# A change to a kernel

A Trainium2 kernel in raw Bass. Each change is traced through the code before it is run; then its result is given, and at the end why.

## The inputs

From the reference program:

~~~python
kernel_name = 'mk_prb_d1_jaxref_r8_487780'
_drawn_inputs = setup_inputs
def setup_inputs(seed: int=0):
    np.random.seed(seed)
    _w = jnp.asarray
    def _L0_attn_setup():
        import jax, jax.numpy as jnp
        import numpy as np
        B, S, H = (2, 1024, 128)
        NUM_HEADS = 16
        HEAD_DIM = H // NUM_HEADS
        KERNEL = 7
        DILATION = 1
        SCALE = 1.0 / np.sqrt(HEAD_DIM)
        key = jax.random.key(seed)
        ks = jax.random.split(key, 9)
        init = 0.02
        return {'hidden_states': jax.random.normal(ks[0], (B, S, H), dtype=jnp.float32), 'w_q': jax.random.normal(ks[1], (H, H), dtype=jnp.float32) * init, 'b_q': jnp.zeros((H,), dtype=jnp.float32), 'w_k': jax.random.normal(ks[2], (H, H), dtype=jnp.float32) * init, 'b_k': jnp.zeros((H,), dtype=jnp.float32), 'w_v': jax.random.normal(ks[3], (H, H), dtype=jnp.float32) * init, 'b_v': jnp.zeros((H,), dtype=jnp.float32), 'w_o': jax.random.normal(ks[4], (H, H), dtype=jnp.float32) * init, 'b_o': jnp.zeros((H,), dtype=jnp.float32)}
    _L0_attn_in = _L0_attn_setup()
    def _L0_ffn_setup():
        import jax, jax.numpy as jnp
        import numpy as np
        E = 8
        K = 2
        R = 64
        ALPHA = 128.0
        SCALING = ALPHA / R
        key = jax.random.key(seed)
        k0, k1, k2, k3 = jax.random.split(key, 4)
        B, S, D = (4, 512, 128)
        x = jax.random.normal(k0, (B, S, D), jnp.float32)
        Wg = jax.random.normal(k1, (E, D), jnp.float32) * 0.02
        bg = jnp.zeros((E,), jnp.float32)
        W1 = jax.random.normal(k2, (E, R, D), jnp.float32) * (1.0 / np.sqrt(D))
        W2 = jax.random.normal(k3, (E, D, R), jnp.float32) * 0.02
        return {'x': x, 'Wg': Wg, 'bg': bg, 'W1': W1, 'W2': W2}
    _L0_ffn_in = _L0_ffn_setup()
    _d = {'L0_attn_hidden_states': _L0_attn_in['hidden_states'], 'L0_attn_w_q': _L0_attn_in['w_q'], 'L0_attn_b_q': _L0_attn_in['b_q'], 'L0_attn_w_k': _L0_attn_in['w_k'], 'L0_attn_b_k': _L0_attn_in['b_k'], 'L0_attn_w_v': _L0_attn_in['w_v'], 'L0_attn_b_v': _L0_attn_in['b_v'], 'L0_attn_w_o': _L0_attn_in['w_o'], 'L0_attn_b_o': _L0_attn_in['b_o'], 'L0_ffn_Wg': _L0_ffn_in['Wg'], 'L0_ffn_bg': _L0_ffn_in['bg'], 'L0_ffn_W1': _L0_ffn_in['W1'], 'L0_ffn_W2': _L0_ffn_in['W2']}
    _x0 = _d['L0_attn_hidden_states']
    _d['L0_attn_hidden_states'] = jax.random.normal(jax.random.fold_in(jax.random.key(seed), 1), (16, 512, 128), dtype=_x0.dtype)
    del _x0
    return _d
def setup_inputs(seed=0):
    import zlib
    import numpy as np
    out = dict(_drawn_inputs(seed))
    spreads = {'L0_attn_b_q': (0.0, 0.8),
     'L0_attn_b_k': (0.0, 0.8),
     'L0_attn_b_v': (0.0, 0.333),
     'L0_attn_b_o': (0.0, 0.1),
     'L0_ffn_bg': (0.0, 0.1)}
    factors = {'L0_attn_w_q': 8.0, 'L0_attn_w_k': 8.0, 'L0_attn_w_v': 2.969}
    for name, (base, spread) in spreads.items():
        noise = np.random.default_rng([zlib.crc32(name.encode()), seed]).standard_normal(out[name].shape)
        drawn = base * np.exp(spread * noise) if base else spread * noise
        out[name] = jnp.asarray(drawn.astype(out[name].dtype))
    for name, factor in factors.items():
        out[name] = (out[name] * factor).astype(out[name].dtype)
    return out
~~~

## The kernel

This version passes the check below. Parts that the changes do not touch are left out, as marked.

~~~python
import numpy as np
import concourse.bass as bass
from concourse import mybir
from contextlib import ExitStack
BATCH, SEQ, DIM = 16, 512, 128
HEADS, HEAD_DIM = 16, 8
WINDOW, REACH = 7, 3
EXPERTS, RANK = 8, 64
SCALING = 128.0 / RANK
SCALE = HEAD_DIM ** -0.5
EPS = 1e-5
P = 128
TOKENS = BATCH * SEQ
PER = TOKENS // P
PARTS = SEQ // PER
HALO = 2 * REACH
SLOTS = PER + HALO
GROUP = 8
GROUPS = PER // GROUP
HALF = GROUP // 2
V0 = 2 * GROUP
K0 = V0 + 2 * GROUP + REACH
PLACES = K0 + SLOTS
HD = HALF * DIM
WH = WINDOW * HEADS
HW = HALF * HEADS
CHUNKS = EXPERTS * RANK // P
PER_CHUNK = P // RANK
GW = GROUP * EXPERTS
C_IDENT = 0
C_TIE = C_IDENT + P
C_EDGE = C_TIE + GW
C_NORM = C_EDGE + 2
NORM_CONSTANTS = (DIM / 4, 1 / DIM, EPS, -0.5)
C_KEEP = C_NORM + GROUP * len(NORM_CONSTANTS)
C_SEL = C_KEEP
C_ONES = C_SEL + CHUNKS * P
C_ALL = C_ONES + P
NEVER = -1e30
TAKEN = -3e38
W_ALL = 3 * DIM + EXPERTS
B_PROJ = W_ALL - DIM
B_ALL = B_PROJ + DIM
NORM_STEPS = 10
TOP_FIRST, TOP_STEPS = 12, 17
def constants():
    c = np.zeros((P, C_ALL), np.float32)
    c[:, C_IDENT:C_IDENT + P] = np.eye(P)
    c[:, C_TIE:C_TIE + GW] = np.tile(np.arange(EXPERTS, 0, -1), GROUP)
# ... lines 50 to 59 left out
    return c
def past(n, least):
    return not isinstance(n, int) or n >= least
def projected(n, j):
    return HALO + n * GROUP + j + 1
def attention_and_experts(nc, x, w_proj, b_proj, bv, wo, bo, w1, w2, const, out):
    f32, f32r = mybir.dt.float32, mybir.dt.float32r
    ALU, ACT, AX = mybir.AluOpType, mybir.ActivationFunctionType, mybir.AxisListType.X
# ... lines 68 to 70 left out
    with ExitStack() as ctx:
        def sb(name, shape, dt=f32):
            return ctx.enter_context(nc.sbuf_tensor(name, shape, dt))
        def pb(name):
            return ctx.enter_context(nc.psum_tensor(name, [P, 512], f32))
        def sem(name):
            return ctx.enter_context(nc.semaphore(name))
        X = sb("X", [P, PER, DIM])
        KV = sb("KV", [P, PLACES, DIM])
        KV_end = sb("KV_end", [P, 2, REACH, DIM])
# ... lines 81 to 96 left out
        prod = [sb(f"prod{h}", [P, WINDOW, HD]) for h in range(2)]
        sc = [sb(f"sc{h}", [P, WINDOW, HW]) for h in range(2)]
        smax = [sb(f"smax{h}", [P, HW]) for h in range(2)]
        ssum = [sb(f"ssum{h}", [P, HW]) for h in range(2)]
        srec = [sb(f"srec{h}", [P, HW]) for h in range(2)]
        scT = sb("scT", [P, HD])
        oT_sb = [sb(f"oT_sb{h}", [P, HD]) for h in range(2)]
        hid = sb("hid", [P, 2 * CHUNKS, HD])
        hidg = sb("hidg", [P, 2 * CHUNKS, HD])
        logit = sb("logit", [P, GROUP, EXPERTS])
        g_top = sb("g_top", [P, 4, GROUP])
        g_dif = sb("g_dif", [P, GW])
# ... lines 109 to 111 left out
        g_exp = sb("g_exp", [P, GW])
# ... lines 113 to 126 left out
        XH = early(P, HALO, DIM)
# ... lines 128 to 134 left out
        front = [pb("front0"), pb("front1")]
        gbank = [pb("gbank0"), pb("gbank1")]
        chain = [pb("chain0"), pb("chain1")]
        ybank = [pb("ybank0"), pb("ybank1")]
        ident = const_sb[:, C_IDENT:C_IDENT + P]
        tie = const_sb[:, C_TIE:C_TIE + GW]
        edge = [const_sb[:, C_EDGE:C_EDGE + 1], const_sb[:, C_EDGE + 1:C_EDGE + 2]]
# ... lines 142 to 160 left out
        s_xlo = sem("s_xlo")
        s_qkv = sem("s_qkv")
        s_qkv_sb = sem("s_qkv_sb")
        s_top = sem("s_top")
        s_gexp = sem("s_gexp")
        s_gate = sem("s_gate")
# ... lines 167 to 170 left out
        s_hid = sem("s_hid")
        s_hidg = sem("s_hidg")
        s_qk = sem("s_qk")
        s_scT = sem("s_scT")
        s_scT_sb = sem("s_scT_sb")
# ... lines 176 to 178 left out
        s_dif = sem("s_dif")
# ... lines 180 to 183 left out
        s_pv = sem("s_pv")
# ... lines 185 to 187 left out
        s_y = sem("s_y")
        s_res = sem("s_res")
# ... lines 190 to 193 left out
        def spread(a, *dims):
            return bass.AP(a.tensor, a.offset, [list(a.ap[0]), *map(list, dims)])
# ... lines 196 to 216 left out
        def _(pool):
# ... lines 218 to 251 left out
            def probabilities(t, h):
                pool.wait_ge(s_rec, 2 * t + h + 1)
                nc.gpsimd.tensor_tensor(sc[h][:], sc[h][:],
                                        spread(srec[h][:, 0:1], [0, WINDOW], [1, HW]),
                                        ALU.mult).then_inc(s_prob, 1)
            def body(t, attend=True, ahead=True):
                if ahead:
                    scale_and_shift(t + 3, GROUP)
                if attend:
                    for h in range(2):
                        probabilities(t, h)
            scale_and_shift(0, HALO)
            scale_and_shift(1, GROUP)
            body(-1, attend=False)
            with pool.Fori(0, GROUPS - 2) as t:
                body(t)
            body(GROUPS - 2, ahead=False)
            body(GROUPS - 1, ahead=False)
        @block.scalar
        def _(act):
            act.dma_start(const_sb[:], const[:, 0:C_KEEP]).then_inc(s_const, 16)
# ... lines 273 to 281 left out
            def normalise(stage, row, count):
                act.wait_ge(s_norm, stage + 1)
                if past(stage, 1):
                    act.wait_ge(s_xT, 2 * stage)
                for j in range(count):
                    last = act.activation(xn[:, j, :], row(j), ACT.Identity,
                                          bias=shift[:, j:j + 1], scale=rstd[:, j:j + 1])
                last.then_inc(s_xn, 1)
            def group_normalise(n):
                normalise(n + 1, lambda j: X[:, bass.ds(n * GROUP + j, 1), :], GROUP)
            def high_part(stage, counts):
                for h, count in enumerate(counts):
                    act.wait_ge(s_xT, 2 * stage + h + 1)
                    act.activation(x_hi[:, h * HALF:h * HALF + count, :],
                                   front[h][:, 0:count * P], ACT.Copy).then_inc(s_xhi, 1)
            def halo_in():
                for j in range(HALO):
                    act.wait_ge(s_qkv, j + 1)
                    if j < REACH:
                        dst = spread(KV[:, V0 + j, 0:1], [(K0 - V0) * DIM, 2], [1, DIM])
                    else:
                        dst = KV_end[:, :, j - REACH, :]
                    act.activation(dst, front[j % 2][:, 0:2 * DIM].rearrange("p (c n) -> p c n", c=2),
                                   ACT.Copy).then_inc(s_qkv_sb, 1)
            def group_in(n):
                for j in range(GROUP):
                    act.wait_ge(s_qkv, projected(n, j))
                    if j == 0 and past(n, 2):
                        act.wait_ge(s_pv, 2 * n - 2)
                        act.wait_ge(s_qk, 2 * n - 2)
                    v = KV[:, bass.ds(n * GROUP + (V0 + REACH + j), 1), :]
                    act.activation(spread(v, [(K0 - V0) * DIM, 2], [1, DIM]),
                                   front[j % 2][:, 0:2 * DIM].rearrange("p (c n) -> p c n", c=2), ACT.Copy)
                    act.activation(KV[:, bass.ds(n * GROUP + j, 1), :],
                                   front[j % 2][:, 2 * DIM:3 * DIM], ACT.Copy)
                    if j == 0 and past(n, 1):
                        act.wait_ge(s_top, TOP_STEPS * (n - 1) + 2)
                    act.activation(logit[:, j, :], front[j % 2][:, 3 * DIM:W_ALL], ACT.Copy)\
                        .then_inc(s_qkv_sb, 1)
            def hidden(n, chunks):
                for i in chunks:
                    act.wait_ge(s_h, 2 * CHUNKS * n + i + 1)
                    if past(n, 1):
                        act.wait_ge(s_hidg, 2 * CHUNKS * (n - 1) + i + 1)
                    act.activation(hid[:, i, :], front[i % 2][:], ACT.Gelu).then_inc(s_hid, 1)
            def gates_in(n):
                if past(n, 1):
                    act.wait_ge(s_gb, 2 * CHUNKS * n)
                for h in range(2):
                    act.wait_ge(s_gT, 2 * n + h + 1)
                    act.activation(gT[0:2 * EXPERTS, h * HD:(h + 1) * HD],
                                   gbank[h][0:2 * EXPERTS, :], ACT.Copy).then_inc(s_gT_sb, 1)
            def exponentials(t, h):
                act.wait_ge(s_dif, 2 * t + h + 1)
                act.activation(sc[h][:], sc[h][:], ACT.Exp, scale=SCALE).then_inc(s_exp, 1)
            def attention_in(t, h):
                act.wait_ge(s_oT, 2 * t + h + 1)
                act.activation(oT_sb[h][:], chain[h][:], ACT.Copy).then_inc(s_oT_sb, 1)
            def body(t, attend=True, after=True, ahead=True):
                u = t + 1
                if after:
                    group_in(u)
                else:
                    act.wait_ge(s_pv, 2 * t)
                    act.wait_ge(s_qk, 2 * t)
                    end = spread(KV[:, V0 + REACH + PER, 0:1], [(K0 - V0) * DIM, 2], [1, REACH * DIM])
                    act.activation(end, KV_end[:].rearrange("p c j n -> p c (j n)"), ACT.Copy)\
                        .then_inc(s_qkv_sb, 1)
                if attend:
                    act.wait_ge(s_scT, t + 1)
                    act.activation(scT[0:WH, :], chain[0][0:WH, :], ACT.Copy).then_inc(s_scT_sb, 1)
                if after:
                    act.wait_ge(s_top, TOP_STEPS * u + 2)
                    if past(u, 1):
                        act.wait_ge(s_gate, u)
                    act.activation(g_exp[:], g_dif[:], ACT.Exp).then_inc(s_gexp, 1)
                if attend:
                    exponentials(t, 0)
                if ahead:
                    group_normalise(t + 2)
                if attend:
                    exponentials(t, 1)
                if after:
                    hidden(u, (0, 1))
                    gates_in(u)
                    hidden(u, range(2, 2 * CHUNKS))
                if attend:
                    attention_in(t, 0)
                if ahead:
                    high_part(t + 3, (HALF, HALF))
                if attend:
                    attention_in(t, 1)
            normalise(0, lambda j: XH[:, j, :], HALO)
            high_part(0, (HALF, HALO - HALF))
            group_normalise(0)
            halo_in()
            high_part(1, (HALF, HALF))
            body(-1, attend=False)
            with act.Fori(0, GROUPS - 2) as t:
                body(t)
            body(GROUPS - 2, ahead=False)
            body(GROUPS - 1, after=False, ahead=False)
        @block.vector
        def _(dve):
            nc.vector.memset(bias_r[:].bitcast(f32), 0.0).then_inc(s_zero, 1)
            nc.vector.memset(gT[:].bitcast(f32), 0.0).then_inc(s_zero, 1)
            def low_part(stage, counts):
                for h, count in enumerate(counts):
                    dve.wait_ge(s_xhi, 2 * stage + h + 1)
                    rows = slice(h * HALF, h * HALF + count)
                    nc.vector.tensor_tensor(x_lo[:, rows, :],
                                            front[h][:, 0:count * P].rearrange("p (j n) -> p j n", n=P),
                                            x_hi[:, rows, :].bitcast(f32), ALU.subtract).then_inc(s_xlo, 1)
            def statistics(stage, row, count):
                if past(stage, 1):
                    dve.wait_ge(s_norm, stage)
                for j in range(count):
                    last = nc.vector.bn_stats(st6[:, j, :], row(j))
                    yield
                last.then_inc(s_stat, 1)
            def group_statistics(n):
                dve.wait_ge(s_x, 16 * (n + 1))
                yield from statistics(n + 1, lambda j: X[:, bass.ds(n * GROUP + j, 1), :], GROUP)
# ... lines 405 to 429 left out
            def weigh(n):
# ... lines 431 to 446 left out
                nc.vector.tensor_tensor(gates[:, :, EXPERTS:2 * EXPERTS], by_token(g_sel2[:]),
                                        gates[:, :, 0:EXPERTS].bitcast(f32), ALU.subtract)\
                    .then_inc(s_gate, 1)
                assert step[0] == TOP_STEPS
            def products(t, h, last):
                if h == 0:
                    dve.wait_ge(s_qkv_sb, projected(t, GROUP - 1))
                else:
                    dve.wait_ge(s_qkv_sb, projected(t + 1, 0 if last else REACH - 1))
                if past(t, 1):
                    dve.wait_ge(s_oT, 2 * t + h - 1)
                slot = t * GROUP + h * HALF
                q = KV[:, bass.ds(slot, HALF), :]
                nc.vector.tensor_tensor(
                    spread(prod[h][:, 0, 0:1], [DIM, WINDOW], [WINDOW * DIM, HALF], [1, DIM]),
                    spread(q, [0, WINDOW], [DIM, HALF], [1, DIM]),
                    spread(windows(K0, slot), [DIM, WINDOW], [DIM, HALF], [1, DIM]),
                    ALU.mult).then_inc(s_qk, 1)
            def scores(t):
                dve.wait_ge(s_qk, 2 * t + 2)
                if past(t, 1):
                    dve.wait_ge(s_oT_sb, 2 * t)
                nc.vector.tensor_reduce(chain[1][:, 0:HALF * WH],
                                        spread(prod[1][:, 0, 0:1], [HEAD_DIM, HALF * WH], [1, HEAD_DIM]),
                                        AX, ALU.add).then_inc(s_score[1], 1)
            def less_maximum(t, h, first, last):
                dve.wait_ge(s_score[h], t + 1)
                s = chain[h][:, 0:HALF * WH]
                masks = []
                if first and h == 0:
                    masks = [(j, 0, REACH - j, 0) for j in range(REACH)]
                if last and h == 1:
                    masks = [(HALF - 1 - i, WINDOW - REACH + i, WINDOW, 1) for i in range(REACH)]
                for i, (j, a, b, side) in enumerate(masks):
                    part = s[:, j * WH + a * HEADS:j * WH + b * HEADS]
# ... lines 482 to 494 left out
            def total(t, h):
                dve.wait_ge(s_exp, 2 * t + h + 1)
                nc.vector.tensor_reduce(ssum[h][:], spread(sc[h][:, 0, 0:1], [1, HW], [HW, WINDOW]),
                                        AX, ALU.add).then_inc(s_sum, 1)
                dve.wait_ge(s_sum, 2 * t + h + 1)
                nc.vector.reciprocal(srec[h][:], ssum[h][:]).then_inc(s_rec, 1)
            def weighted(t, h):
                dve.wait_ge(s_prob, 2 * t + h + 1)
                nc.vector.tensor_tensor(
                    spread(prod[h][:, 0, 0:1], [HD, WINDOW], [HEAD_DIM, HW], [1, HEAD_DIM]),
                    spread(sc[h][:, 0, 0:1], [HW, WINDOW], [1, HW], [0, HEAD_DIM]),
                    spread(windows(V0, t * GROUP + h * HALF), [DIM, WINDOW], [HEAD_DIM, HW], [1, HEAD_DIM]),
                    ALU.mult).then_inc(s_pv, 1)
            def gate(n, pair):
                for i in (2 * pair, 2 * pair + 1):
                    dve.wait_ge(s_hid, 2 * CHUNKS * n + i + 1)
                    dve.wait_ge(s_gb, 2 * CHUNKS * n + i + 1)
                    if i % CHUNKS == 0 and past(n, 1):
                        dve.wait_ge(s_w2, 2 * (n - 1) + i // CHUNKS + 1)
                    nc.vector.tensor_tensor(hidg[:, i, :], hid[:, i, :], gbank[i % 2][:],
                                            ALU.mult).then_inc(s_hidg, 1)
            def result(t, h):
                dve.wait_ge(s_y, 2 * t + h + 1)
                xs = X[:, bass.ds(t * GROUP + h * HALF, HALF), :]
                nc.vector.tensor_tensor(xs, xs, ybank[h][:].rearrange("p (j n) -> p j n", j=HALF),
                                        ALU.add).then_inc(s_res, 1)
            def body(t, attend=True, after=True, ahead=True, first=False, last=False):
                if after:
                    low_part(t + 2, (HALF, HALF))
                if attend:
                    products(t, 0, last)
                    gate(t, 3)
                    if not first:
                        for h in range(2):
                            result(t - 1, h)
                    products(t, 1, last)
                rest = group_statistics(t + 2) if ahead else iter(())
                if after:
                    choose(t + 1, lambda: next(rest, None))
                for _ in rest:
                    pass
                if attend:
                    less_maximum(t, 0, first, last)
                    scores(t)
                    less_maximum(t, 1, first, last)
                    total(t, 0)
                if after:
                    weigh(t + 1)
                if attend:
                    total(t, 1)
                if after:
                    gate(t + 1, 0)
                if attend:
                    weighted(t, 0)
                if after:
                    gate(t + 1, 1)
                if attend:
                    weighted(t, 1)
                if after:
                    gate(t + 1, 2)
            prep = [0]
            def prepared(ins, wait=False):
                prep[0] += 1
                ins.then_inc(s_prep, 1)
                if wait:
                    dve.wait_ge(s_prep, prep[0])
# ... lines 561 to 579 left out
            low_part(0, (HALF, HALO - HALF))
            prepared(nc.vector.tensor_copy(bv_rep, spread(bv_col, [0, 64])))
            assert prep[0] == PREP_BV
            split(w1_hi[:], w1_lo[:], w1_raw, s_w1, 16)
            prepared(nc.vector.tensor_copy(sel_r[:], const_raw[:, 0:CHUNKS * P]))
            dve.wait_ge(s_bvo, 1)
            full = slice(B_PROJ, B_ALL)
            prepared(nc.vector.tensor_tensor(bias_raw[:, full], gbank[1][0:64, 0:DIM], bias_raw[:, full],
                                             ALU.add), wait=True)
            prepared(nc.vector.tensor_copy(bias_hi[:, full], bias_raw[:, full]), wait=True)
            prepared(nc.vector.tensor_copy(bias_r[0:1, full], bias_hi[0:1, full].bitcast(f32)))
            prepared(nc.vector.tensor_tensor(bias_r[32:33, full], bias_raw[32:33, full],
                                             bias_hi[32:33, full].bitcast(f32), ALU.subtract))
            assert prep[0] == PREP_ALL
            body(-1, attend=False)
            body(0, first=True)
            with dve.Fori(1, GROUPS - 2) as t:
                body(t)
            body(GROUPS - 2, ahead=False)
            body(GROUPS - 1, after=False, ahead=False, last=True)
            for h in range(2):
                result(GROUPS - 1, h)
        @block.tensor
        def _(pe):
            def transposes(stage, counts):
                pe.wait_ge(s_xn, stage + 1)
                for h, count in enumerate(counts):
                    if isinstance(stage, int) and stage == 1:
                        pe.wait_ge(s_qkv_sb, HALO - 1 + h)
                    elif past(stage, 2):
                        pe.wait_ge(s_hid, 2 * CHUNKS * (stage - 1) - 1 + h)
                    for j in range(count):
                        last = nc.tensor.transpose(front[h][:, j * P:(j + 1) * P],
                                                   xn[:, h * HALF + j, :], ident)
                    last.then_inc(s_xT, 1)
            def project(n, count, width):
                for j in range(count):
                    if j % HALF == 0:
                        pe.wait_ge(s_xlo, 2 * (n + 1) + (2 if j or count > HALF else 1))
                    if j >= 2:
                        pe.wait_ge(s_qkv_sb, projected(n, j - 2) if past(n, 0) else j - 1)
                    bank = front[j % 2]
                    nc.tensor.matmul(bank[:, DIM:width], ones_r[:], bias_r[:, 0:width - DIM],
                                     start=True, stop=False, skip_group_check=True)
                    for a, b in ((x_hi, wp_lo), (x_lo, wp_hi), (x_hi, wp_hi)):
                        last = nc.tensor.matmul(bank[:, 0:width], a[:, j, :], b[:, 0:width], start=False,
                                                stop=a is x_hi and b is wp_hi, skip_group_check=True)
                    last.then_inc(s_qkv, 1)
# ... lines 628 to 638 left out
            def scores(t):
                pe.wait_ge(s_scT_sb, t + 1)
                for j in range(HALF):
                    last = nc.tensor.transpose(chain[0][:, j * WH:(j + 1) * WH],
                                               scT[0:WH, j * P:(j + 1) * P], ident[0:WH, 0:WH])
                last.then_inc(s_score[0], 1)
            def experts_out(t, h):
                pe.wait_ge(s_hidg, 2 * CHUNKS * t + (h + 1) * CHUNKS)
                if past(t, 1):
                    pe.wait_ge(s_res, 2 * t + h - 1)
                nc.tensor.matmul(ybank[h][:], ones_r[:], spread(bias_r[:, B_PROJ:B_PROJ + 1], [0, HALF], [1, DIM]),
                                 start=True, stop=False, skip_group_check=True)
                for j in range(HALF):
                    for m in range(CHUNKS):
                        last = nc.tensor.matmul(ybank[h][:, j * DIM:(j + 1) * DIM],
                                                hidg[:, h * CHUNKS + m, j * P:(j + 1) * P],
                                                w2_sb[:, m, :],
                                                start=False, stop=False, skip_group_check=True)
                last.then_inc(s_w2, 1)
            def hidden(n, chunks):
                for i in chunks:
                    if i < 2:
                        pe.wait_ge(s_qkv_sb, projected(n, GROUP - 2 + i))
                    else:
                        pe.wait_ge(s_hid, 2 * CHUNKS * n + i - 1)
                    h, m = i // CHUNKS, i % CHUNKS
                    for a, b in ((w1_lo, x_hi), (w1_hi, x_lo), (w1_hi, x_hi)):
                        last = nc.tensor.matmul(front[i % 2][:], a[:, m * P:(m + 1) * P],
                                                b[:, h * HALF:(h + 1) * HALF, :],
                                                start=a is w1_lo, stop=a is w1_hi and b is x_hi)
                    last.then_inc(s_h, 1)
            def gates_T(n):
                pe.wait_ge(s_gate, n + 1)
                if past(n, 1):
                    pe.wait_ge(s_hidg, 2 * CHUNKS * n)
                for h in range(2):
                    for j in range(HALF):
                        last = nc.tensor.transpose(gbank[h][0:2 * EXPERTS, j * P:(j + 1) * P],
                                                   gates[:, h * HALF + j, :].bitcast(f32), ident)
                    last.then_inc(s_gT, 1)
            def gates_spread(n, pair):
                for i in (2 * pair, 2 * pair + 1):
                    h, m = i // CHUNKS, i % CHUNKS
                    if i < 2:
                        pe.wait_ge(s_gT_sb, 2 * n + 2)
                    else:
                        pe.wait_ge(s_hidg, 2 * CHUNKS * n + i - 1)
                    nc.tensor.matmul(gbank[i % 2][:], sel_r[:, m * P:(m + 1) * P],
                                     gT[:, h * HD:(h + 1) * HD], start=True, stop=True)\
                        .then_inc(s_gb, 1)
            def attention_out(t, h):
                pe.wait_ge(s_pv, 2 * t + h + 1)
                for j in range(HALF):
                    for k in range(WINDOW):
                        last = nc.tensor.matmul(chain[h][:, j * P:(j + 1) * P],
                                                prod[h][:, k, j * DIM:(j + 1) * DIM], ident,
                                                is_transpose=True, start=k == 0, stop=k == WINDOW - 1)
                last.then_inc(s_oT, 1)
            def project_out(t, h):
                pe.wait_ge(s_oT_sb, 2 * t + h + 1)
                for j in range(HALF):
                    last = nc.tensor.matmul(ybank[h][:, j * DIM:(j + 1) * DIM],
                                            oT_sb[h][:, j * P:(j + 1) * P], w_out[:],
                                            start=False, stop=True, skip_group_check=True)
                last.then_inc(s_y, 1)
            def body(t, attend=True, after=True, ahead=True):
                u = t + 1
                if after:
                    project(u, GROUP, W_ALL)
                if attend:
                    scores_T(t)
                    experts_out(t, 0)
                    scores(t)
                    experts_out(t, 1)
                if after:
                    hidden(u, (0, 1))
                    gates_T(u)
                    gates_spread(u, 0)
                    hidden(u, range(2, 2 * CHUNKS))
                    gates_spread(u, 1)
                if attend:
                    attention_out(t, 0)
                    project_out(t, 0)
                if after:
                    gates_spread(u, 2)
                if ahead:
                    transposes(t + 3, (HALF, HALF))
                if attend:
                    attention_out(t, 1)
                    project_out(t, 1)
                if after:
                    gates_spread(u, 3)
            pe.wait_ge(s_const, 16)
            transposes(0, (HALF, HALO - HALF))
            pe.wait_ge(s_prep, PREP_PROJ)
            project(-1, HALO, 2 * DIM)
            transposes(1, (HALF, HALF))
            pe.wait_ge(s_prep, PREP_BV)
            pe.wait_ge(s_w2in, 16 * 2)
            nc.tensor.matmul(gbank[1][0:64, 0:DIM], bv_rep, w_out[:], start=True, stop=True)\
                .then_inc(s_bvo, 1)
            pe.wait_ge(s_prep, PREP_ALL)
            body(-1, attend=False)
            body(0)
            with pe.Fori(1, GROUPS - 2) as t:
                body(t)
            body(GROUPS - 2, ahead=False)
            body(GROUPS - 1, after=False, ahead=False)
PREP_PROJ, PREP_BV, PREP_ALL = 6, 7, 14
def kernel(**inputs):
    import numpy as _np
# ... lines 750 to 769 left out
    args = [nc.dram_tensor(k, v.shape, _mybir.dt.from_np(v.dtype), kind="ExternalInput").ap()
            for k, v in arrays.items()]
    args.append(nc.dram_tensor("out_0_dram", (BATCH, SEQ, DIM), _mybir.dt.float32, kind="ExternalOutput").ap())
# ... lines 773 to 776 left out
~~~

## The check

Each version is built for the chip and then run in the instruction-level simulator with its race detector on. The run must end, and the outputs must be finite and agree with the reference within bounds. A version can fail by a data race, a semaphore race, a deadlock, NaN or inf, wrong values, a read of memory that it has not written, or a refusal by the build. The simulator fills memory that was never written with NaN and refuses most reads of bytes that still belong to an earlier tile. The race detector takes semaphore waits and drains, with what follows from them, as order. Queue order serves between TensorE's matmuls and transposes, except in the row-tile case below; on another engine it does not order a compute instruction's write after an earlier compute instruction's read, whatever the distance. It also counts as data races, when nothing orders them, two engines on one PSUM bank and 32-partition quadrant, reads included; two matmuls from different row tiles of one tiling mode into one bank and quadrant; and two Pool instructions in which different Q7 cores both read or both write the same 16 partitions, the cores being counted from each operand's start partition. A wait on an engine's compute instruction covers its earlier compute instructions. Most reads of SBUF or PSUM bytes last written under another tensor's name are refused, padding included.

## Change 1, to the kernel above

~~~diff
--- before.py
+++ after.py
@@ -18,8 +18,8 @@
 GROUP = 8
 GROUPS = PER // GROUP
 HALF = GROUP // 2
-V0 = 2 * GROUP
-K0 = V0 + 2 * GROUP + REACH
+V0 = 3 * GROUP
+K0 = V0 + 3 * GROUP + REACH
 PLACES = K0 + SLOTS
 HD = HALF * DIM
 WH = WINDOW * HEADS
@@ -60,6 +60,8 @@
     return c
 def past(n, least):
     return not isinstance(n, int) or n >= least
+def active(n):
+    return not isinstance(n, int) or 0 <= n < GROUPS
 def projected(n, j):
     return HALO + n * GROUP + j + 1
 def attention_and_experts(nc, x, w_proj, b_proj, bv, wo, bo, w1, w2, const, out):
@@ -97,8 +99,8 @@
         prod = [sb(f"prod{h}", [P, WINDOW, HD]) for h in range(2)]
         sc = [sb(f"sc{h}", [P, WINDOW, HW]) for h in range(2)]
         smax = [sb(f"smax{h}", [P, HW]) for h in range(2)]
+        srec = [sb(f"srec{h}", [P, HW]) for h in range(2)]
         ssum = [sb(f"ssum{h}", [P, HW]) for h in range(2)]
-        srec = [sb(f"srec{h}", [P, HW]) for h in range(2)]
         scT = sb("scT", [P, HD])
         oT_sb = [sb(f"oT_sb{h}", [P, HD]) for h in range(2)]
         hid = sb("hid", [P, 2 * CHUNKS, HD])
@@ -135,6 +137,7 @@
         front = [pb("front0"), pb("front1")]
         gbank = [pb("gbank0"), pb("gbank1")]
         chain = [pb("chain0"), pb("chain1")]
+        rounds = [front[0], front[1], chain[1]]
         ybank = [pb("ybank0"), pb("ybank1")]
         ident = const_sb[:, C_IDENT:C_IDENT + P]
         tie = const_sb[:, C_TIE:C_TIE + GW]
@@ -254,19 +257,20 @@
                 nc.gpsimd.tensor_tensor(sc[h][:], sc[h][:],
                                         spread(srec[h][:, 0:1], [0, WINDOW], [1, HW]),
                                         ALU.mult).then_inc(s_prob, 1)
-            def body(t, attend=True, ahead=True):
-                if ahead:
-                    scale_and_shift(t + 3, GROUP)
-                if attend:
+            def body(t):
+                if active(t + 3):
+                    scale_and_shift(t + 4, GROUP)
+                if active(t):
                     for h in range(2):
                         probabilities(t, h)
             scale_and_shift(0, HALO)
             scale_and_shift(1, GROUP)
-            body(-1, attend=False)
-            with pool.Fori(0, GROUPS - 2) as t:
-                body(t)
-            body(GROUPS - 2, ahead=False)
-            body(GROUPS - 1, ahead=False)
+            for t in (-2, -1, 0):
+                body(t)
+            with pool.Fori(1, GROUPS - 3) as t:
+                body(t)
+            for t in (GROUPS - 3, GROUPS - 2, GROUPS - 1):
+                body(t)
         @block.scalar
         def _(act):
             act.dma_start(const_sb[:], const[:, 0:C_KEEP]).then_inc(s_const, 16)
@@ -301,29 +305,29 @@
                         dst = spread(KV[:, V0 + j, 0:1], [(K0 - V0) * DIM, 2], [1, DIM])
                     else:
                         dst = KV_end[:, :, j - REACH, :]
-                    act.activation(dst, front[j % 2][:, 0:2 * DIM].rearrange("p (c n) -> p c n", c=2),
+                    act.activation(dst, rounds[j % 3][:, 0:2 * DIM].rearrange("p (c n) -> p c n", c=2),
                                    ACT.Copy).then_inc(s_qkv_sb, 1)
             def group_in(n):
                 for j in range(GROUP):
                     act.wait_ge(s_qkv, projected(n, j))
-                    if j == 0 and past(n, 2):
-                        act.wait_ge(s_pv, 2 * n - 2)
-                        act.wait_ge(s_qk, 2 * n - 2)
+                    if j == 0 and past(n, 3):
+                        act.wait_ge(s_pv, 2 * n - 4)
+                        act.wait_ge(s_qk, 2 * n - 4)
                     v = KV[:, bass.ds(n * GROUP + (V0 + REACH + j), 1), :]
                     act.activation(spread(v, [(K0 - V0) * DIM, 2], [1, DIM]),
-                                   front[j % 2][:, 0:2 * DIM].rearrange("p (c n) -> p c n", c=2), ACT.Copy)
+                                   rounds[j % 3][:, 0:2 * DIM].rearrange("p (c n) -> p c n", c=2), ACT.Copy)
                     act.activation(KV[:, bass.ds(n * GROUP + j, 1), :],
-                                   front[j % 2][:, 2 * DIM:3 * DIM], ACT.Copy)
+                                   rounds[j % 3][:, 2 * DIM:3 * DIM], ACT.Copy)
                     if j == 0 and past(n, 1):
                         act.wait_ge(s_top, TOP_STEPS * (n - 1) + 2)
-                    act.activation(logit[:, j, :], front[j % 2][:, 3 * DIM:W_ALL], ACT.Copy)\
+                    act.activation(logit[:, j, :], rounds[j % 3][:, 3 * DIM:W_ALL], ACT.Copy)\
                         .then_inc(s_qkv_sb, 1)
             def hidden(n, chunks):
                 for i in chunks:
                     act.wait_ge(s_h, 2 * CHUNKS * n + i + 1)
                     if past(n, 1):
                         act.wait_ge(s_hidg, 2 * CHUNKS * (n - 1) + i + 1)
-                    act.activation(hid[:, i, :], front[i % 2][:], ACT.Gelu).then_inc(s_hid, 1)
+                    act.activation(hid[:, i, :], rounds[i % 3][:], ACT.Gelu).then_inc(s_hid, 1)
             def gates_in(n):
                 if past(n, 1):
                     act.wait_ge(s_gb, 2 * CHUNKS * n)
@@ -337,50 +341,52 @@
             def attention_in(t, h):
                 act.wait_ge(s_oT, 2 * t + h + 1)
                 act.activation(oT_sb[h][:], chain[h][:], ACT.Copy).then_inc(s_oT_sb, 1)
-            def body(t, attend=True, after=True, ahead=True):
-                u = t + 1
-                if after:
-                    group_in(u)
-                else:
-                    act.wait_ge(s_pv, 2 * t)
-                    act.wait_ge(s_qk, 2 * t)
-                    end = spread(KV[:, V0 + REACH + PER, 0:1], [(K0 - V0) * DIM, 2], [1, REACH * DIM])
-                    act.activation(end, KV_end[:].rearrange("p c j n -> p c (j n)"), ACT.Copy)\
-                        .then_inc(s_qkv_sb, 1)
-                if attend:
-                    act.wait_ge(s_scT, t + 1)
-                    act.activation(scT[0:WH, :], chain[0][0:WH, :], ACT.Copy).then_inc(s_scT_sb, 1)
-                if after:
-                    act.wait_ge(s_top, TOP_STEPS * u + 2)
-                    if past(u, 1):
-                        act.wait_ge(s_gate, u)
-                    act.activation(g_exp[:], g_dif[:], ACT.Exp).then_inc(s_gexp, 1)
-                if attend:
-                    exponentials(t, 0)
-                if ahead:
+            def gate_exp(n):
+                act.wait_ge(s_top, TOP_STEPS * n + 2)
+                if past(n, 1):
+                    act.wait_ge(s_gate, n)
+                act.activation(g_exp[:], g_dif[:], ACT.Exp).then_inc(s_gexp, 1)
+            def scores_in(t):
+                act.wait_ge(s_scT, t + 1)
+                act.activation(scT[0:WH, :], chain[0][0:WH, :], ACT.Copy).then_inc(s_scT_sb, 1)
+            def halo_end_in():
+                act.wait_ge(s_qk, 2 * (GROUPS - 2))
+                end = spread(KV[:, V0 + REACH + PER, 0:1], [(K0 - V0) * DIM, 2], [1, REACH * DIM])
+                act.activation(end, KV_end[:].rearrange("p c j n -> p c (j n)"), ACT.Copy)\
+                    .then_inc(s_qkv_sb, 1)
+            def body(t):
+                if active(t + 1):
+                    gate_exp(t + 1)
+                if active(t) and past(t, 1):
+                    attention_in(t - 1, 1)
+                if active(t):
+                    scores_in(t)
+                if active(t + 2):
                     group_normalise(t + 2)
-                if attend:
-                    exponentials(t, 1)
-                if after:
-                    hidden(u, (0, 1))
-                    gates_in(u)
-                    hidden(u, range(2, 2 * CHUNKS))
-                if attend:
+                if active(t):
+                    for h in range(2):
+                        exponentials(t, h)
+                if active(t + 1):
+                    gates_in(t + 1)
+                    hidden(t + 1, range(2 * CHUNKS))
+                if active(t + 2):
+                    high_part(t + 3, (HALF, HALF))
+                if active(t):
                     attention_in(t, 0)
-                if ahead:
-                    high_part(t + 3, (HALF, HALF))
-                if attend:
-                    attention_in(t, 1)
+                if active(t + 2):
+                    group_in(t + 2)
+                elif t + 2 == GROUPS:
+                    halo_end_in()
             normalise(0, lambda j: XH[:, j, :], HALO)
             high_part(0, (HALF, HALO - HALF))
-            group_normalise(0)
             halo_in()
-            high_part(1, (HALF, HALF))
-            body(-1, attend=False)
-            with act.Fori(0, GROUPS - 2) as t:
-                body(t)
-            body(GROUPS - 2, ahead=False)
-            body(GROUPS - 1, after=False, ahead=False)
+            for t in (-2, -1, 0):
+                body(t)
+            with act.Fori(1, GROUPS - 3) as t:
+                body(t)
+            for t in (GROUPS - 3, GROUPS - 2, GROUPS - 1):
+                body(t)
+            attention_in(GROUPS - 1, 1)
         @block.vector
         def _(dve):
             nc.vector.memset(bias_r[:].bitcast(f32), 0.0).then_inc(s_zero, 1)
@@ -392,6 +398,11 @@
                     nc.vector.tensor_tensor(x_lo[:, rows, :],
                                             front[h][:, 0:count * P].rearrange("p (j n) -> p j n", n=P),
                                             x_hi[:, rows, :].bitcast(f32), ALU.subtract).then_inc(s_xlo, 1)
+            def result(t, h):
+                dve.wait_ge(s_y, 2 * t + h + 1)
+                xs = X[:, bass.ds(t * GROUP + h * HALF, HALF), :]
+                nc.vector.tensor_tensor(xs, xs, ybank[h][:].rearrange("p (j n) -> p j n", j=HALF),
+                                        ALU.add).then_inc(s_res, 1)
             def statistics(stage, row, count):
                 if past(stage, 1):
                     dve.wait_ge(s_norm, stage)
@@ -448,11 +459,11 @@
                                         gates[:, :, 0:EXPERTS].bitcast(f32), ALU.subtract)\
                     .then_inc(s_gate, 1)
                 assert step[0] == TOP_STEPS
-            def products(t, h, last):
+            def products(t, h):
                 if h == 0:
                     dve.wait_ge(s_qkv_sb, projected(t, GROUP - 1))
                 else:
-                    dve.wait_ge(s_qkv_sb, projected(t + 1, 0 if last else REACH - 1))
+                    dve.wait_ge(s_qkv_sb, projected(t + 1, REACH - 1 if active(t + 1) else 0))
                 if past(t, 1):
                     dve.wait_ge(s_oT, 2 * t + h - 1)
                 slot = t * GROUP + h * HALF
@@ -469,13 +480,13 @@
                 nc.vector.tensor_reduce(chain[1][:, 0:HALF * WH],
                                         spread(prod[1][:, 0, 0:1], [HEAD_DIM, HALF * WH], [1, HEAD_DIM]),
                                         AX, ALU.add).then_inc(s_score[1], 1)
-            def less_maximum(t, h, first, last):
+            def less_maximum(t, h):
                 dve.wait_ge(s_score[h], t + 1)
                 s = chain[h][:, 0:HALF * WH]
                 masks = []
-                if first and h == 0:
+                if isinstance(t, int) and t == 0 and h == 0:
                     masks = [(j, 0, REACH - j, 0) for j in range(REACH)]
-                if last and h == 1:
+                if not active(t + 1) and h == 1:
                     masks = [(HALF - 1 - i, WINDOW - REACH + i, WINDOW, 1) for i in range(REACH)]
                 for i, (j, a, b, side) in enumerate(masks):
                     part = s[:, j * WH + a * HEADS:j * WH + b * HEADS]
@@ -513,45 +524,40 @@
                         dve.wait_ge(s_w2, 2 * (n - 1) + i // CHUNKS + 1)
                     nc.vector.tensor_tensor(hidg[:, i, :], hid[:, i, :], gbank[i % 2][:],
                                             ALU.mult).then_inc(s_hidg, 1)
-            def result(t, h):
-                dve.wait_ge(s_y, 2 * t + h + 1)
-                xs = X[:, bass.ds(t * GROUP + h * HALF, HALF), :]
-                nc.vector.tensor_tensor(xs, xs, ybank[h][:].rearrange("p (j n) -> p j n", j=HALF),
-                                        ALU.add).then_inc(s_res, 1)
-            def body(t, attend=True, after=True, ahead=True, first=False, last=False):
-                if after:
-                    low_part(t + 2, (HALF, HALF))
-                if attend:
-                    products(t, 0, last)
-                    gate(t, 3)
-                    if not first:
-                        for h in range(2):
-                            result(t - 1, h)
-                    products(t, 1, last)
-                rest = group_statistics(t + 2) if ahead else iter(())
-                if after:
+            def body(t):
+                if active(t):
+                    products(t, 0)
+                rest = group_statistics(t + 3) if active(t + 3) else iter(())
+                if active(t + 1):
                     choose(t + 1, lambda: next(rest, None))
                 for _ in rest:
                     pass
-                if attend:
-                    less_maximum(t, 0, first, last)
+                if active(t):
+                    products(t, 1)
+                    if past(t, 1):
+                        result(t - 1, 0)
+                        result(t - 1, 1)
+                if active(t + 1):
+                    weigh(t + 1)
+                if active(t):
                     scores(t)
-                    less_maximum(t, 1, first, last)
+                    less_maximum(t, 0)
+                    less_maximum(t, 1)
                     total(t, 0)
-                if after:
-                    weigh(t + 1)
-                if attend:
                     total(t, 1)
-                if after:
+                if active(t + 1):
                     gate(t + 1, 0)
-                if attend:
+                if active(t):
                     weighted(t, 0)
-                if after:
+                if active(t + 1):
                     gate(t + 1, 1)
-                if attend:
+                    gate(t + 1, 2)
+                if active(t + 2):
+                    low_part(t + 3, (HALF, HALF))
+                if active(t):
                     weighted(t, 1)
-                if after:
-                    gate(t + 1, 2)
+                if active(t + 1):
+                    gate(t + 1, 3)
             prep = [0]
             def prepared(ins, wait=False):
                 prep[0] += 1
@@ -580,6 +586,7 @@
             low_part(0, (HALF, HALO - HALF))
             prepared(nc.vector.tensor_copy(bv_rep, spread(bv_col, [0, 64])))
             assert prep[0] == PREP_BV
+            body(-2)
             split(w1_hi[:], w1_lo[:], w1_raw, s_w1, 16)
             prepared(nc.vector.tensor_copy(sel_r[:], const_raw[:, 0:CHUNKS * P]))
             dve.wait_ge(s_bvo, 1)
@@ -591,12 +598,12 @@
             prepared(nc.vector.tensor_tensor(bias_r[32:33, full], bias_raw[32:33, full],
                                              bias_hi[32:33, full].bitcast(f32), ALU.subtract))
             assert prep[0] == PREP_ALL
-            body(-1, attend=False)
-            body(0, first=True)
-            with dve.Fori(1, GROUPS - 2) as t:
-                body(t)
-            body(GROUPS - 2, ahead=False)
-            body(GROUPS - 1, after=False, ahead=False, last=True)
+            for t in (-1, 0):
+                body(t)
+            with dve.Fori(1, GROUPS - 3) as t:
+                body(t)
+            for t in (GROUPS - 3, GROUPS - 2, GROUPS - 1):
+                body(t)
             for h in range(2):
                 result(GROUPS - 1, h)
         @block.tensor
@@ -605,20 +612,24 @@
                 pe.wait_ge(s_xn, stage + 1)
                 for h, count in enumerate(counts):
                     if isinstance(stage, int) and stage == 1:
-                        pe.wait_ge(s_qkv_sb, HALO - 1 + h)
+                        pe.wait_ge(s_qkv_sb, HALF + h)
                     elif past(stage, 2):
                         pe.wait_ge(s_hid, 2 * CHUNKS * (stage - 1) - 1 + h)
                     for j in range(count):
                         last = nc.tensor.transpose(front[h][:, j * P:(j + 1) * P],
                                                    xn[:, h * HALF + j, :], ident)
                     last.then_inc(s_xT, 1)
-            def project(n, count, width):
-                for j in range(count):
-                    if j % HALF == 0:
-                        pe.wait_ge(s_xlo, 2 * (n + 1) + (2 if j or count > HALF else 1))
-                    if j >= 2:
-                        pe.wait_ge(s_qkv_sb, projected(n, j - 2) if past(n, 0) else j - 1)
-                    bank = front[j % 2]
+            def project(n, positions, width):
+                for j in positions:
+                    if j == 0:
+                        pe.wait_ge(s_xlo, 2 * (n + 1) + 2)
+                    if j >= 3:
+                        pe.wait_ge(s_qkv_sb, projected(n, j - 3) if past(n, 0) else j - 2)
+                    elif j == 2 and isinstance(n, int) and n == 0:
+                        pe.wait_ge(s_qkv_sb, HALO)
+                    elif j == 2 and past(n, 1):
+                        pe.wait_ge(s_hid, 2 * CHUNKS * n - 2)
+                    bank = rounds[j % 3]
                     nc.tensor.matmul(bank[:, DIM:width], ones_r[:], bias_r[:, 0:width - DIM],
                                      start=True, stop=False, skip_group_check=True)
                     for a, b in ((x_hi, wp_lo), (x_lo, wp_hi), (x_hi, wp_hi)):
@@ -659,11 +670,15 @@
                 for i in chunks:
                     if i < 2:
                         pe.wait_ge(s_qkv_sb, projected(n, GROUP - 2 + i))
+                    elif i == 2:
+                        pe.wait_ge(s_qkv_sb, projected(n, GROUP - 3))
+                        if past(n, 1):
+                            pe.wait_ge(s_dif, 2 * n)
                     else:
-                        pe.wait_ge(s_hid, 2 * CHUNKS * n + i - 1)
+                        pe.wait_ge(s_hid, 2 * CHUNKS * n + i - 2)
                     h, m = i // CHUNKS, i % CHUNKS
                     for a, b in ((w1_lo, x_hi), (w1_hi, x_lo), (w1_hi, x_hi)):
-                        last = nc.tensor.matmul(front[i % 2][:], a[:, m * P:(m + 1) * P],
+                        last = nc.tensor.matmul(rounds[i % 3][:], a[:, m * P:(m + 1) * P],
                                                 b[:, h * HALF:(h + 1) * HALF, :],
                                                 start=a is w1_lo, stop=a is w1_hi and b is x_hi)
                     last.then_inc(s_h, 1)
@@ -688,6 +703,11 @@
                         .then_inc(s_gb, 1)
             def attention_out(t, h):
                 pe.wait_ge(s_pv, 2 * t + h + 1)
+                if h == 1:
+                    if active(t + 2):
+                        pe.wait_ge(s_qkv_sb, projected(t + 2, GROUP - 3))
+                    elif active(t + 1):
+                        pe.wait_ge(s_hid, 2 * CHUNKS * (t + 2) - 2)
                 for j in range(HALF):
                     for k in range(WINDOW):
                         last = nc.tensor.matmul(chain[h][:, j * P:(j + 1) * P],
@@ -701,49 +721,59 @@
                                             oT_sb[h][:, j * P:(j + 1) * P], w_out[:],
                                             start=False, stop=True, skip_group_check=True)
                 last.then_inc(s_y, 1)
-            def body(t, attend=True, after=True, ahead=True):
-                u = t + 1
-                if after:
-                    project(u, GROUP, W_ALL)
-                if attend:
+            def body(t):
+                u, v = t + 1, t + 2
+                if active(t):
+                    if past(t, 1):
+                        attention_out(t - 1, 1)
                     scores_T(t)
+                    if past(t, 1):
+                        project_out(t - 1, 1)
+                if active(u):
+                    hidden(u, (0, 1))
+                if active(t):
+                    scores(t)
                     experts_out(t, 0)
-                    scores(t)
+                if active(u):
+                    gates_T(u)
+                if active(t):
                     experts_out(t, 1)
-                if after:
-                    hidden(u, (0, 1))
-                    gates_T(u)
+                if active(u):
                     gates_spread(u, 0)
-                    hidden(u, range(2, 2 * CHUNKS))
+                    hidden(u, (2, 3, 4))
                     gates_spread(u, 1)
-                if attend:
+                    hidden(u, (5, 6, 7))
+                    gates_spread(u, 2)
+                if active(v):
+                    transposes(v + 1, (HALF, HALF))
+                if active(t):
                     attention_out(t, 0)
+                if active(u):
+                    gates_spread(u, 3)
+                if active(v):
+                    project(v, range(4), W_ALL)
+                if active(t):
                     project_out(t, 0)
-                if after:
-                    gates_spread(u, 2)
-                if ahead:
-                    transposes(t + 3, (HALF, HALF))
-                if attend:
-                    attention_out(t, 1)
-                    project_out(t, 1)
-                if after:
-                    gates_spread(u, 3)
+                if active(v):
+                    project(v, range(4, GROUP), W_ALL)
             pe.wait_ge(s_const, 16)
             transposes(0, (HALF, HALO - HALF))
             pe.wait_ge(s_prep, PREP_PROJ)
-            project(-1, HALO, 2 * DIM)
-            transposes(1, (HALF, HALF))
+            project(-1, range(HALO), 2 * DIM)
+            body(-2)
             pe.wait_ge(s_prep, PREP_BV)
             pe.wait_ge(s_w2in, 16 * 2)
             nc.tensor.matmul(gbank[1][0:64, 0:DIM], bv_rep, w_out[:], start=True, stop=True)\
                 .then_inc(s_bvo, 1)
             pe.wait_ge(s_prep, PREP_ALL)
-            body(-1, attend=False)
-            body(0)
-            with pe.Fori(1, GROUPS - 2) as t:
-                body(t)
-            body(GROUPS - 2, ahead=False)
-            body(GROUPS - 1, after=False, ahead=False)
+            for t in (-1, 0):
+                body(t)
+            with pe.Fori(1, GROUPS - 3) as t:
+                body(t)
+            for t in (GROUPS - 3, GROUPS - 2, GROUPS - 1):
+                body(t)
+            attention_out(GROUPS - 1, 1)
+            project_out(GROUPS - 1, 1)
 PREP_PROJ, PREP_BV, PREP_ALL = 6, 7, 14
 def kernel(**inputs):
     import numpy as _np
~~~

### Trace

**Step 1. The diff in order.**
- `V0` 16→24 and `K0` 35→51. `PLACES` is 121, and `KV` grows by 16 rows of 512 B, which is 8 KiB.
- `active(n)` is new. `srec` and `ssum` swap declaration order.
- `rounds = [front0, front1, chain1]` makes `chain[1]` a third rotating bank.
- Pool: stage t+4 is prepared in body(t), and the loop is 1..4.
- Act: `halo_in`, `group_in` and `hidden` use `rounds[.. % 3]`. KV waits become `2n-4` from n=3. The body is reordered, `group_in(t+2)` is last, and `halo_end_in` waits only on `s_qk`.
- DVE: `result` moves, statistics run for t+3, `low_part(t+3)` comes late, `gate(t+1,3)` ends the body, and `body(-2)` runs before `split(w1...)`.
- PE: new waits in `transposes`, `project`, `hidden` and `attention_out(.,1)`. `attention_out(t-1,1)` moves into body(t).

**Step 2. KV overlap.** PER=64, GROUPS=8. Q(n) writes slots 8n..8n+7, V(n) writes 27+8n..34+8n and K(n) writes 54+8n..61+8n.
Q(3) writes 24..31, which hold V indices 0..7. In general Q(n) covers V indices 8n-24..8n-17, last read by group n-3, so `s_pv` must be 2(n-2) = 2n-4, as written.
V(3) writes 51..58, K indices 0..7, with the same arithmetic on `s_qk`. For n=2, Q ends at 23 and V at 50, so neither needs a wait.
At the end, V goes to slots 91..93, K indices 40..42, last read by group 5. `act.wait_ge(s_qk, 2 * (GROUPS - 2))` gives 12, exactly groups 0..5. K end slots 118..120 are fresh. That wait also covers Act's own earlier `KV_end` write, through DVE's `s_qkv_sb` waits.

**Step 3. Loop and stage counts.** `Fori(1, 5)` runs 1..4, so t+3 is at most 7 and `active` on a register is truly active. Pool prepares stages 0, 1, then 2,3,4, then 5..8: nine in all. DVE statistics take groups 1..7 in bodies -2..4; group 0's would be in lines left out. `s_qkv_sb` totals 6+64+1=71, and the last `products(7,1)` waits for `projected(8,0)`=71.

**Step 4. Front banks.** `transposes(1)` waits 4 and 5. Halo rounds j=3 (front0) and j=4 (front1) are the last of each, so it agrees. Later stages wait `8(stage-1)-1+h`: `hidden` i=6 is front0 and i=7 is front1, matching. `hidden(n,(0,1))` waits for j=6 and j=7, again front0 and front1. `project` j=0 waits for both halves' `s_xlo`, and each low part follows its `s_xhi`.

**Step 5. chain[1], the new sharing.** These neighbouring uses are checked.
- Halo j=5 to `project(0)` j=2: waits HALO=6.
- `project(n)` j=5 to `hidden(n)` i=2: `projected(n, GROUP - 3)`, which is j=5. For n≥1, `s_dif` 2n also covers DVE's reads for group n-1.
- `hidden(n-1)` i=5 to `project(n)` j=2: `8n-2`, the sixth Gelu.
- `project(t+2)` j=5 to `attention_out(t,1)`: `projected(t+2,5)`. At t=6 it is `s_hid` 62, which is 56+6.
- `attention_out(t-1,1)` to DVE `scores(t)`: `s_oT_sb` 2t.

Question: `scores(0)` has no `s_oT_sb` wait, and `products(0,1)` waits only for 17, while `group_in(1)` j=5 drains at 20. Does DVE hit chain1 too soon? Before both lies `choose(1)`, which needs all eight `logit` rows of group 1. Its wait lines are left out; the printed structure gives no other source for those rows, so nothing printed shows a race.

**Step 6. PSUM flags.** Each project round starts with a `start=True` matmul. The Trainium skill's PSUM page says this clears the written bits of the whole bank on the touched quadrants, so columns 0:DIM overwrite correctly in chain1 as well. On ybank1, `project_out(t-1,1)` precedes `experts_out(t,1)`, which waits `s_res` 2t. On ybank0, experts precede the projection of the same group.

**Step 7. chain0 and oT_sb.** `project_out(t-1,0)` waits for `s_oT_sb` 2t-1 before `scores_T(t)`. `attention_in(t-1,1)` rewrites `oT_sb[1]` only after `s_oT` 2t, which follows PE's `project_out(t-2,1)`. scT likewise is guarded by `s_scT`.

**Step 8. Same-engine hazards on DVE.** `less_maximum(t,0)` rewrites `sc[0]` after `s_score[0]`, whose chain contains `attention_out(t-1,1)` and so `s_pv` 2t. For h=1, `s_oT_sb` 2t covers it. `choose(t+1)` rewrites gate scratch after `weigh(t)`: Act's `group_in(t+1)` follows `gates_in(t)`, which depends on `s_gate`, so its logits arrive later. `weigh(t+1)` rewrites `gates` after DVE has met `s_gb` counts that PE issues past `gates_T(t)`. `gate(t+1,0)` waits `s_w2` 2t+1, from `experts_out(t,0)`.

**Step 9. x_hi and x_lo.** `high_part(t+3)` waits on transposes that PE issues after all `hidden(t+1)`. The TensorE page has matmuls completing in program order, so the old values have been read.

**Step 10. Deadlock, middle trip.** PE starts with `s_pv` 2t, from the previous DVE body before `gate(t,3)`. Act's `gate_exp(t+1)` needs `choose(t+1)`, which needs the previous Act body's `group_in(t+1)`. `scores_in` needs `scores_T`; then DVE totals, Pool probabilities and `weighted(t,0)` follow. Pool's `scale_and_shift(t+4)` stands before them, and it needs statistics (earlier in DVE) and perhaps `s_xn` t+4, which Act reaches before the exponentials. `gates_spread(u,2)` needs `gate(u,1)`, which follows `weighted(t,0)`. Transposes then release `high_part`, `low_part` and `weighted(t,1)`. `attention_out(t,0)` needs only `weighted(t,0)`. `gates_spread(u,3)` i=7 needs hidg 8u+6, from `gate(u,2)`, placed before `low_part`. `project(v)` j=3 needs Act `group_in(v)`, preceded by `attention_in(t,0)`, already fed. No cycle appears.

**Step 11. Start and tail.** PE `body(-2)` needs only PREP_PROJ items: `bias_r` columns 0:264. DVE later writes 264:392, which are different bytes. DVE `body(-2)` needs s_xhi 3 and 4, from PE before the `s_bvo` matmul, so `s_bvo` still comes. At the tail, `attention_in(7,1)`, `attention_out(7,1)` and `project_out(7,1)` are all present, and `result(7,h)` meets `s_y` 15 and 16.
The placement of `early` tiles is left out. If they lay in KV, `group_in(0)` would now precede `split(w1...)`; nothing printed says so.

**Step 12. Space.** Many tensors are left out, so the total cannot be formed. The growth is 8 KiB, and the visible large tensors sum to well below 208 KiB.

**Step 13. Forecast.** No printed line fails. The riskiest new access is DVE's `scores(t)` and its neighbours on chain1, closed by `pe.wait_ge(s_dif, 2 * n)` and `s_oT_sb` 2t, with t=0 resting on `choose(1)`. Remaining doubt lies in unseen `early` placement and space. A pass is expected.

Verdict before the run: it passes the check (chance of passing: 80 in 100).

### Result

The version passed the check.

## Why change 1 passed

A near version deadlocked:

~~~text
DeadlockException: Deadlock detected!
simulate(): machine quiescent with 68 timeline(s) still parked — deadlock:
  core 0 I-1033: parked on SemWait { wait: SyncWait { sync_type: semaphore, id: 110, ant_name: Some("s_bvo"), wait_mode: sem_ge_imm, wait_value: Some(1), wait_reg: None }, receive_overhead_ns: 7 }
  core 0 I-143: parked on SemWait { wait: SyncWait { sync_type: semaphore, id: 111, ant_name: Some("s_stat"), wait_mode: sem_ge_imm, wait_value: Some(3), wait_reg: None }, receive_overhead_ns: 35 }
[cut]
~~~

From that version to this one:

~~~diff
--- before.py
+++ after.py
@@ -587,4 +587,5 @@
             prepared(nc.vector.tensor_copy(bv_rep, spread(bv_col, [0, 64])))
             assert prep[0] == PREP_BV
+            body(-2)
             split(w1_hi[:], w1_lo[:], w1_raw, s_w1, 16)
             prepared(nc.vector.tensor_copy(sel_r[:], const_raw[:, 0:CHUNKS * P]))
@@ -598,5 +599,5 @@
                                              bias_hi[32:33, full].bitcast(f32), ALU.subtract))
             assert prep[0] == PREP_ALL
-            for t in (-2, -1, 0):
+            for t in (-1, 0):
                 body(t)
             with dve.Fori(1, GROUPS - 3) as t:
~~~

The easiest place to break was the prologue, where DVE and PE must each pass a handover to the other. PE runs `body(-2)` before the `gbank[1]` matmul that increments `s_bvo`. Its `project(0, range(4), W_ALL)` starts with `pe.wait_ge(s_xlo, 2 * (n + 1) + 2)`, which is 4. `low_part(0)` gives `s_xlo` 2; counts 3 and 4 come from `low_part(1)`, which DVE runs only inside its own `body(-2)`.

In the near version that `body(-2)` came after `dve.wait_ge(s_bvo, 1)`. DVE then waits for a matmul queued behind PE's wait for `s_xlo` 4, and DVE never produces that count. The message shows `s_bvo` parked at 1. It also shows a wait for `s_stat` 3, likely Pool's for stage 2 (its wait line is left out). That count comes from `group_statistics(1)`, also in DVE's `body(-2)`. The `s_xlo` wait is not in the printed part of the message.

The added `body(-2)` before `split(w1_hi[:], ...)` supplies both counts before DVE stops at `s_bvo`. The rule comes from the code: each engine runs its block in order, so an increment placed behind a wait cannot help to meet that wait.

On a chip. No chip run of this version is shown, and a pass in the simulator leaves that open.

The trace in hindsight. The forecast was right. Step 11 decided it by placing DVE's `body(-2)` ahead of `s_bvo`, but checked only one direction. Its "PE `body(-2)` needs only PREP_PROJ items" is false: `project(0)` also waits for `s_xlo` 4 from DVE's `low_part(1)`, and for `s_qkv_sb` 6 from Act at j=2. Its "s_xhi 3 and 4, from PE" is false too: Act's `high_part(1)` increments them, after PE's transposes.

Steps 5 (`choose`), 10 (Pool's waits), 11 (`early` placement) and 12 (space) leaned on left-out lines. The pass settles those doubts for the build and this check: no race on `chain[1]` at t=0, no harmful `early` overlap, and the tensors fit.

To carry over. When a software pipeline is made one stage deeper, walk the prologue engine by engine: for every one-off handover such as `s_bvo`, list what the producing engine must pass first, and check that whatever the waiting engine must supply for those counts, itself or through another engine, comes before its own wait.
